# A change to a kernel

A Trainium2 kernel in raw Bass. Each change is traced through the code before it is run; then its result is given, and at the end why.

## The inputs

The reference program's inputs, by name, type and shape:

~~~text
x: float32 [2, 1024, 256]
ctx_1024: float32 [2, 77, 256]
mask_BxSxS2_bk1: bool [2, 1024, 77]
L0_attn_W_qkv: float32 [256, 3072]
L0_attn_W_o1: float32 [1024, 256]
L0_attn_W_o2: float32 [256, 256]
L0_attn_gamma: float32 [256]
L0_xattn_Wq: float32 [256, 256]
L0_xattn_bq: float32 [256]
L0_xattn_Wk: float32 [256, 256]
L0_xattn_bk: float32 [256]
L0_xattn_Wv: float32 [256, 256]
L0_xattn_bv: float32 [256]
L0_xattn_Wo: float32 [256, 256]
L0_xattn_bo: float32 [256]
L0_ffn_expert_sel: float32 [64, 256]
L0_ffn_keys: float32 [64, 256, 128]
L0_ffn_values: float32 [64, 128, 256]
~~~

## The kernel

This version passes the check below. Parts that the changes do not touch are left out, as marked.

~~~python
from contextlib import ExitStack
import numpy as np
import concourse.bass as bass
from concourse import mybir
F32 = mybir.dt.float32
F32R = mybir.dt.float32r
BF16 = mybir.dt.bfloat16
U32 = mybir.dt.uint32
I32 = mybir.dt.int32
U8 = mybir.dt.uint8
ALU = mybir.AluOpType
ACT = mybir.ActivationFunctionType
AX = mybir.AxisListType.X
P = 128
BATCH, SEQ, DIM = 2, 1024, 256
HEADS, DH = 16, 64
PAIRS = HEADS // 2
KT = DIM // P
TT = SEQ // P
HALF = 512
EPS = 1e-5
SK = 77
NEG = -3.0e38
DX = DIM // HEADS
CHUNK = 4
# ... lines 26 to 29 left out
def last_unit(half, m):
    return 2 * (CHUNK * (half + 1) - 1) + m
TILES_IN = BATCH * TT
# ... lines 33 to 41 stand in the diff
STEPS = UNITS + LAG
PROJ_AT = {1: 0, 3: 1, 5: 2, 7: 3, 11: 4, 15: 5}
XT_AT = {4: 0, 5: 1, 6: 2, 7: 3}
FIRST_PROJ_AT = {8: 0, 10: 1, 12: 2, 14: 3, 16: 4, 17: 5}
# ... lines 46 to 52 left out
def transpose_chunks():
    out, seen = [], {"dve": 0, "act": 0}
# ... lines 55 to 65 left out
def build_program(nc, t):
    ctx = ExitStack()
    with ctx:
        def sem(name):
            return ctx.enter_context(nc.semaphore(name))
        def sb_in(c, name, shape, dt=F32):
            return c.enter_context(nc.sbuf_tensor(name, shape, dt))
        ps = [ctx.enter_context(nc.psum_tensor(f"bank{i}", [P, HALF], F32)) for i in range(4, 8)]
        sc = ctx.enter_context(nc.psum_tensor("scores", [P, 4, HALF], F32))
        tb, ob, pj = ps[0:2], ps[2], ps[3]
        def proj_bank(j, first):
            return pj[:] if first or j in (0, 3) else sc[:, 2 * j - 1, :]
        ident = sb_in(ctx, "ident", [P, P])
# ... lines 79 to 81 left out
        mv = sb_in(ctx, "mv", [P, TT, 2])
        veps = sb_in(ctx, "veps", [P, TT])
        std = sb_in(ctx, "std", [P, TT])
        rstd = sb_in(ctx, "rstd", [P, TT])
# ... lines 86 to 113 left out
        ctx2 = ExitStack()
# ... lines 115 to 136 left out
        s_x1 = sem("s_x1"); s_st = sem("s_st")
        x1c = sb_in(ctx2, "x1c", [P, TT, DIM])
        maskc = sb_in(ctx2, "maskc", [P, TT, SK], U8)
        wx = sb_in(ctx2, "wx", [P, 4, KT, DIM])
        sel_w = sb_in(ctx2, "sel_w", [P, KT, EXPERTS])
        bqk = sb_in(ctx2, "bqk", [P, 2, KT])
# ... lines 143 to 167 stand in the diff
        qT = sb_in(m2, "qT", [P, KT, SEQ])
        sx = sb_in(m2, "sx", [P, SXBUFS, HEADS // 2, SK])
        mx = sb_in(m2, "mx", [P, 2, HEADS // 2])
        ptx = sb_in(m2, "ptx", [P, HEADS, HALF])
        kT = sb_in(m2, "kT", [P, KT, SK])
        kblk = sb_in(m2, "kblk", [P, KT, HEADS // 2, SK])
        itotal = sb_in(m2, "itotal", [P, 2, HALF])
        el = sb_in(m2, "el", [P, TT, EXPERTS])
        sel = sb_in(m2, "sel", [P, TT, EXPERTS])
# ... lines 177 to 219 stand in the diff
        s_kv = sem("s_kv"); s_kvd = sem("s_kvd")
        s_var2 = sem("s_var2"); s_std2 = sem("s_std2"); s_ln = sem("s_ln")
        s_tr2 = sem("s_tr2"); s_trv = sem("s_trv"); s_tra = sem("s_tra")
        s_q2 = sem("s_q2"); s_qd = sem("s_qd")
        s_sx = sem("s_sx"); s_mxx = sem("s_mxx"); s_sub = sem("s_sub"); s_ex = sem("s_ex")
        s_px = sem("s_px"); s_pxv = sem("s_pxv"); s_pxa = sem("s_pxa")
# ... lines 226 to 243 stand in the diff
        def pairs(eng, b, body):
            again = b < BATCH - 1
            with eng.Fori(0, PAIRS // 2 - 1) as it:
# ... lines 247 to 253 left out
        def evac_chunks(eng, name, PB, what, copy):
            for idx, (m, c, tiles, who, _) in enumerate(CHUNKS):
# ... lines 256 to 259 left out
                if m == "sums":
                    copy(inv_b[:], tb[idx % 2][:]).then_inc(s_ev[name], 1)
# ... lines 262 to 268 left out
        def taken(eng, name, b, u):
# ... lines 270 to 274 left out
            at = P * (i % CHUNK)
            dst = ptx[0:SK, 8 * m + 4 * j:8 * m + 4 * j + 4, at:at + P]
            src = tb[j][0:SK, :].rearrange("s (h q) -> s h q", h=4)
# ... lines 278 to 282 left out
        def _(sp):
# ... lines 284 to 288 left out
            def stack(PT, u):
                for which in range(2):
                    sp.wait_ge(s_lo, PT * 4 + 2 * (which + 1))
                    for hh in range(2):
                        for part in range(2):
                            rows = slice(64 * part + 32 * hh, 64 * part + 32 * hh + 32)
                            for buf, hl in ((qk_hi, 0), (qk_lo, 1)):
                                src = buf[rows, which, :].bitcast(F32)
                                if which == 0:
                                    at = 64 * hl + 32 * part
                                    sp.dma_start(stk[at:at + 32, u, hh, 0, :].bitcast(F32), src).then_inc(s_stk[u], 16)
                                else:
                                    for dup in range(2):
                                        at = 64 * dup + 32 * part
                                        sp.dma_start(stk[at:at + 32, u, hh, 1 + hl, :].bitcast(F32), src).then_inc(s_stk[u], 16)
# ... lines 304 to 318 left out
            for b in range(BATCH):
                def body(PB, pair, pair2, u, use, nxt, nxt2, first):
                    if nxt2:
                        sp.wait_ge(s_pj, (PB + 1) * 6)
                        load_w(pair2, u)
                    if nxt and first:
                        sp.wait_ge(s_rot, PB * 4 + 4)
# ... lines 326 to 338 stand in the diff
                sp.wait_ge(s_st, (b + 1) * 16)
# ... lines 340 to 372 stand in the diff
            def scale_wq(PT, u, use):
                pool.wait_ge(s_w[u], (use + 1) * 16)
                apart(pool)
                pool.tensor_scalar(wbuf[:, u, :, 0:P], wbuf[:, u, :, 0:P], DH ** -0.5, None, ALU.mult).then_inc(s_wq, 1)
            def rotate(PT):
                for j in range(4):
# ... lines 379 to 381 left out
                    pool.tensor_tensor(rot[:, j % 2], t1[:, j % 2], t2[:, j % 2], ALU.add).then_inc(s_rot, 1)
                    pool.wait_ge(s_rot, PT * 4 + j + 1)
                    pool.wait_ge(s_hi, PT * 4 + j + 1)
                    dst = slice(HALF * (j % 2), HALF * (j % 2 + 1))
                    pool.tensor_tensor(qk_lo[:, j // 2, dst], rot[:, j % 2], qk_hi[:, j // 2, dst].bitcast(F32),
                                       ALU.subtract).then_inc(s_lo, 1)
# ... lines 388 to 390 left out
            for b in range(BATCH):
                def body(PB, pair, pair2, u, use, nxt, nxt2, first):
                    if nxt:
                        rotate(PB + 1)
# ... lines 395 to 435 stand in the diff
                if j == 0:
                    pe.wait_ge(s_wq, PT + 1)
                    if first:
                        pe.wait_ge(s_xta, PT // PAIRS * 2 + 2)
                        pe.wait_ge(s_xtv, PT // PAIRS * 2 + 2)
# ... lines 441 to 452 left out
                else:
                    for i in range(4):
                        tt = 4 * (j - 4) + i
# ... lines 456 to 522 left out
            for b in range(BATCH):
                def body(PB, pair, pair2, u, use, nxt, nxt2, first):
                    at = FIRST_PROJ_AT if first else PROJ_AT
# ... lines 526 to 554 left out
                if b < BATCH - 1:
                    pe.wait_ge(s_v, (b + 1) * (2 * PAIRS) + 2)
                pe.wait_ge(s_ot, (b + 1) * (2 * PAIRS))
# ... lines 558 to 572 left out
                outputs(0)
                hidden_T(1, 1)
# ... lines 575 to 592 stand in the diff
                    for k in range(KT):
                        pe.matmul(tb[0][:, SK * m:SK * (m + 1)], wx[:, 1, k, P * m:P * (m + 1)], ctxT[:, k, :], start=k == 0, stop=k == KT - 1)
# ... lines 595 to 601 stand in the diff
                    for m in range(KT):
                        for k in range(KT):
# ... lines 604 to 649 left out
                for u in range(UX + LAG):
# ... lines 651 to 654 left out
                    if u in HEADS_OUT_AT:
                        head_out(*HEADS_OUT_AT[u], ob, pj)
                pe.wait_ge(s_sub, b * UX + UX)
# ... lines 658 to 691 stand in the diff
            def tile_keys(n, s):
                pe.wait_ge(s_xg, n + 1)
# ... lines 694 to 697 left out
            def tile_values(n, s):
                pe.wait_ge(s_h, n + 1)
                pe.matmul(sc[:, 2 + s % 2, 0:DIM], hT[:, s % 2, :], vsel[:, s % 2, :],
                          start=True, stop=True).then_inc(s_f2, 1)
# ... lines 702 to 718 left out
        def _(act):
            def exps(PB, n):
# ... lines 721 to 726 left out
                src = sc[:, 2 * (n % 2):2 * (n % 2) + 2, :].rearrange("p a b -> p (a b)")[:, 0:w]
# ... lines 728 to 750 left out
            for b in range(BATCH):
                def body(PB, pair, pair2, u, use, nxt, nxt2, first):
                    at = FIRST_PROJ_AT if first else PROJ_AT
# ... lines 754 to 769 left out
                def relu(c, m):
                    act.wait_ge(s_h1, b * 4 + 2 * c + m + 1)
                    act.activation(h1T[:, m, HALF * c:HALF * (c + 1)], sc[:, 2 * c + m, :], ACT.Relu).then_inc(s_h1a, 1)
# ... lines 773 to 778 left out
            def ln_and_transposes(b, k):
                act.wait_ge(s_var2, b * 2 + k)
                act.activation(std[:], veps[:], ACT.Sqrt).then_inc(s_std2, 1)
# ... lines 782 to 788 stand in the diff
                        act.wait_ge(s_sub, b * UX + u + 1)
# ... lines 790 to 794 left out
                act.activation(el[:], ob[:].rearrange("p (t e) -> p t e", t=TT), ACT.Exp, scale=-1.0).then_inc(s_el, 1)
            act.wait_ge(s_map, 1)
            act.wait_ge(s_keys, 16 * BATCH)
            def keys_of(n, s):
# ... lines 799 to 805 stand in the diff
                for i in range(8):
                    tile_in(it * 8 + i, i)
                    keys_of(it * 8 + (i + 1), i + 1)
            for n in range(MOE_TILES - 8, MOE_TILES):
# ... lines 810 to 815 stand in the diff
            def link(ins):
# ... lines 817 to 820 left out
            def ln_stats(src, tiles=range(TT)):
# ... lines 822 to 827 left out
                dve.tensor_scalar(veps[:], mv[:, :, 1], EPS, None, ALU.add).then_inc(s_var, 1)
# ... lines 829 to 838 left out
            def rope(PT, j, first):
# ... lines 840 to 842 left out
                cols = slice(HALF * (j % 2), HALF * (j % 2 + 1))
# ... lines 844 to 847 left out
            def row_max(PB, n):
# ... lines 849 to 851 left out
                src = sc[:, 2 * (n % 2):2 * (n % 2) + 2, :].rearrange("p a b -> p (a b)")[:, 0:w]
# ... lines 853 to 858 left out
            def out_T(PB, pair, g):
# ... lines 860 to 862 left out
                dst = oT[:, bass.ds(pair, 1), HALF * g:HALF * (g + 1)].rearrange("p o s -> p (o s)")
# ... lines 864 to 874 left out
            for b in range(BATCH):
                def body(PB, pair, pair2, u, use, nxt, nxt2, first):
                    at = FIRST_PROJ_AT if first else PROJ_AT
# ... lines 878 to 908 left out
                for h in range(2):
# ... lines 910 to 922 left out
                    last = dve.tensor_tensor(xb[:, half, :], xb[:, half, :], on[:, half], ALU.add)
                last.then_inc(s_x1, 1)
            steps = [0]
# ... lines 926 to 934 stand in the diff
                for i in range(TT):
                    last = dve.bn_aggr(mv[:, i, :], stats[:, i, :])
                then(last, b)
# ... lines 938 to 947 stand in the diff
                    dve.wait_ge(s_tr2, b * 8 + 4 * (k - 1) + 2 * h + 1)
# ... lines 949 to 965 stand in the diff
                dve.wait_ge(s_kv, b + 1)
# ... lines 967 to 977 left out
                for n in range(4):
                    h, m = n // 2, n % 2
                    dve.wait_ge(s_q2, b * 4 + n + 1)
                    dve.tensor_scalar(qT[:, m, HALF * h:HALF * (h + 1)], q_bank[n][:], bqk[:, 0, m:m + 1], DX ** -0.5,
                                      ALU.add, ALU.mult).then_inc(s_qd, 1)
                def score_max(u):
                    m = u % 2
                    dve.wait_ge(s_sx, b * UX + u + 1)
                    dve.tensor_reduce(mx[:, m, :].rearrange("p (j h) -> p j h", j=2),
                                      sc[:, 2 * m:2 * m + 2, 0:4 * SK].rearrange("p j (h k) -> p j h k", h=4),
                                      axis=AX, op=ALU.max).then_inc(s_mxx, 1)
                def score_shift(u):
# ... lines 990 to 993 left out
                    dve.tensor_tensor(sx[:, u % SXBUFS].rearrange("p (j h) k -> p j h k", j=2),
                                      sc[:, 2 * m:2 * m + 2, 0:4 * SK].rearrange("p j (h k) -> p j h k", h=4),
                                      mx[:, m, :].rearrange("p (j h) -> p j h", j=2).unsqueeze(3).to_broadcast([P, 2, 4, SK]),
                                      ALU.subtract).then_inc(s_sub, 1)
                def normalised(n, out, total):
# ... lines 999 to 1002 left out
                    dve.tensor_tensor(oTc[:, m, HALF * h:HALF * (h + 1)], out[:], itotal[:, n % 2], ALU.mult).then_inc(s_ovd, 1)
# ... lines 1004 to 1012 left out
                for i in range(4):
# ... lines 1014 to 1025 stand in the diff
                then(dve.reciprocal(sel[:], el[:]), b)
                for i in range(TT):
                    last = dve.max(top[:, i, :], sel[:, i, :])
                then(last, b)
# ... lines 1030 to 1054 stand in the diff
                ins.then_inc(s_md, 1)
# ... lines 1056 to 1085 stand in the diff
                e = dve.value_load(etile[0:1, bass.ds(n, 1)], min_val=0, max_val=EXPERTS - 1)
# ... lines 1087 to 1117 stand in the diff
    cos, sin = np.cos(ang).T.astype(np.float32), np.sin(ang).T.astype(np.float32)
# ... lines 1119 to 1136 stand in the diff
def layout(inputs):
    a = {k: np.asarray(v) for k, v in inputs.items()}
# ... lines 1139 to 1157 left out
def make(nc, arrays):
    t = {}
# ... lines 1160 to 1168 stand in the diff
    import concourse.bacc as bacc
    from concourse.bass_utils import run_bass_kernel_spmd
# ... lines 1171 to 1173 left out
    result = run_bass_kernel_spmd(nc, [{"in_" + k: v for k, v in arrays.items()}], core_ids=[0])
    return result.results[0]["out"].reshape(BATCH, SEQ, DIM)
~~~

## The check

Each version is built for the chip and then run in the instruction-level simulator with its race detector on. The run must end, and the outputs must be finite and agree with the reference within bounds. A version can fail by a data race, a semaphore race, a deadlock, NaN or inf, wrong values, a read of memory that it has not written, or a refusal by the build. The simulator fills memory that was never written with NaN and refuses most reads of bytes that still belong to an earlier tile. The race detector takes semaphore waits and drains, with what follows from them, as order. Queue order serves between TensorE's matmuls and transposes, except in the row-tile case below; on another engine it does not order a compute instruction's write after an earlier compute instruction's read, whatever the distance. It also counts as data races, when nothing orders them, two engines on one PSUM bank and 32-partition quadrant, reads included; two matmuls from different row tiles of one tiling mode into one bank and quadrant; and two Pool instructions in which different Q7 cores both read or both write the same 16 partitions, the cores being counted from each operand's start partition. A wait on an engine's compute instruction covers its earlier compute instructions. Most reads of SBUF or PSUM bytes last written under another tensor's name are refused, padding included.

## Change 1, to the kernel above

~~~diff
--- before.py
+++ after.py
@@ -33,9 +33,12 @@
 EXPERTS, TOPK = 64, 4
 NOTES = TT * TOPK
 HID = 128
-PLACES = BATCH * SEQ
 MOE_TILES = BATCH * SEQ * TOPK // P + EXPERTS
 RING = 8
+GROUP = 4
+ROW = DIM + 8
+ENTRIES = TILES_IN * TOPK
+ASSIGNED = BATCH * SEQ * TOPK
 UNITS = 2 * TT
 PROBS = 3
 LAG = 2
@@ -143,25 +146,24 @@
         bvo = sb_in(ctx2, "bvo", [P, 2, DIM])
         ctxT = sb_in(ctx2, "ctxT", [P, KT, SK])
         headm = sb_in(ctx2, "headm", [P, HEADS // 2])
-        x3 = sb_in(ctx2, "x3", [P, TT, DIM])
+        x3 = sb_in(ctx2, "x3", [P, TT, ROW])
         vz = sb_in(ctx2, "vz", [SK, HEADS, 2 * DX])
         onez = sb_in(ctx2, "onez", [SK, 2, 2 * DX])
         macc = sb_in(ctx2, "macc", [P, EXPERTS], BF16)
         tri_b = sb_in(ctx2, "tri_b", [P, P], BF16)
         ones_b = sb_in(ctx2, "ones_b", [P, P], BF16)
         iota_e = sb_in(ctx2, "iota_e", [P, EXPERTS])
-        tokid = sb_in(ctx2, "tokid", [P, TILES_IN])
+        tok4 = sb_in(ctx2, "tok4", [P, TILES_IN])
+        place_c = sb_in(ctx2, "place_c", [EXPERTS, 4, EXPERTS], BF16)
         x2 = sb_in(ctx2, "x2", [P, TILES_IN, DIM])
         keys = sb_in(ctx2, "keys", [P, EXPERTS, KT * HID])
         chose = sb_in(ctx2, "chose", [P, TILES_IN * TOPK, EXPERTS], BF16)
         expert = sb_in(ctx2, "expert", [P, TILES_IN * TOPK])
-        rank = sb_in(ctx2, "rank", [P, TILES_IN * TOPK])
         gate = sb_in(ctx2, "gate", [P, TILES_IN * TOPK])
-        rowidx = sb_in(ctx2, "rowidx", [P, MOE_TILES], U32)
-        etile = sb_in(ctx2, "etile", [P, MOE_TILES], I32)
-        yslot = sb_in(ctx2, "yslot", [P, TILES_IN * TOPK], U32)
-        slots = sb_in(ctx2, "slots", [P, NOTES], U32)
-        tokens = sb_in(ctx2, "tokens", [P, TT])
+        slots = sb_in(ctx2, "slots", [P, ENTRIES], U32)
+        tiles_b = sb_in(ctx2, "tiles_b", [EXPERTS, BATCH, P], BF16)
+        tiles_i = sb_in(ctx2, "tiles_i", [EXPERTS, 2, P], I32)
+        edge = sb_in(ctx2, "edge", [P, 2, EXPERTS])
         m2 = ExitStack()
         mbias = sb_in(m2, "mbias", [P, TT, SK], BF16)
         xTc = sb_in(m2, "xTc", [P, KT, SEQ])
@@ -177,43 +179,34 @@
         top = sb_in(m2, "top", [P, TT, 8])
         topi = sb_in(m2, "topi", [P, TT, 8], U32)
         mch = sb_in(m2, "mch", [P, TT, EXPERTS], BF16)
-        msum = sb_in(m2, "msum", [P, EXPERTS])
-        slotf = sb_in(m2, "slotf", [P, NOTES])
-        zeros = sb_in(m2, "zeros", [P, EXPERTS * PLACES // P])
+        place = sb_in(m2, "place", [P, TT, EXPERTS])
         m2.close()
         q_bank = [ob, pj, tb[0], tb[1]]
         oTc = xTc
+        xln = ptx[:, 4:8, :].rearrange("p a b -> p (a b)").rearrange("p (t d) -> p t d", t=TT)
         prod = ptx[:, 0:NOTES * EXPERTS // HALF, :].rearrange("p a b -> p (a b)").rearrange("p (n e) -> p n e", n=NOTES)
         m3 = ExitStack()
         vals = sb_in(m3, "vals", [P, EXPERTS, DIM])
-        prod3 = x1c[:, :, :].rearrange("p t d -> p (t d)").rearrange("p (n e) -> p n e", n=NOTES)
+        yin = vals[:, :, :].rearrange("p e d -> p (e d)").rearrange("p (t j d) -> p t j d", t=TILES_IN, j=TOPK)
         iota_t = sb_in(m3, "iota_t", [EXPERTS, MOE_TILES])
-        iota_pt = sb_in(m3, "iota_pt", [P, MOE_TILES])
         iota_ee = sb_in(m3, "iota_ee", [EXPERTS, P])
-        cnt = sb_in(m3, "cnt", [EXPERTS, P])
-        cnti = sb_in(m3, "cnti", [EXPERTS, 2, P], I32)
-        tiles_f = sb_in(m3, "tiles_f", [EXPERTS, P])
-        tiles_b = sb_in(m3, "tiles_b", [EXPERTS, P], BF16)
-        first = sb_in(m3, "first", [EXPERTS, P])
-        first_b = sb_in(m3, "first_b", [P, EXPERTS])
-        after = sb_in(m3, "after", [EXPERTS, 1])
-        begun = sb_in(m3, "begun", [EXPERTS, 2, MOE_TILES])
+        iota_j = sb_in(m3, "iota_j", [P, GROUP, TOPK])
+        begin_end = sb_in(m3, "begin_end", [EXPERTS, 4])
         owner = sb_in(m3, "owner", [EXPERTS, MOE_TILES])
-        blockf = sb_in(m3, "blockf", [EXPERTS, P])
-        block_i = sb_in(m3, "block_i", [MOE_TILES, 1], U32)
-        table_t = sb_in(m3, "table_t", [MOE_TILES, P])
-        ybase = sb_in(m3, "ybase", [P, TILES_IN * TOPK])
-        idxb = sb_in(m3, "idxb", [P, 2, RING], U32)
+        etile = sb_in(m3, "etile", [P, MOE_TILES], I32)
+        etile_f = sb_in(m3, "etile_f", [P, MOE_TILES])
+        mine = sb_in(m3, "mine", [P, GROUP, TOPK])
+        which = sb_in(m3, "which", [P, GROUP])
+        dest = sb_in(m3, "dest", [P, 2 * RING], U32)
         xin = x3
         xgT = sb_in(m3, "xgT", [P, 2, KT * P])
         ksel = sb_in(m3, "ksel", [P, 4, KT * HID])
         vsel = sb_in(m3, "vsel", [P, 2, DIM])
         hT = sb_in(m3, "hT", [P, 2, P])
-        ysb = sb_in(m3, "ysb", [P, 4, DIM])
+        ysb = x1c
         m3.close()
         ctx2.close()
         s_c2 = sem("s_c2")
-        s_zr = sem("s_zr"); s_zero = sem("s_zero")
         s_keys = sem("s_keys"); s_vals = sem("s_vals")
         s_x1c = sem("s_x1c"); s_mask = sem("s_mask"); s_ctx = sem("s_ctx")
         s_cd = sem("s_cd")
@@ -226,18 +219,20 @@
         s_ov = sem("s_ov"); s_tot = sem("s_tot"); s_ovd = sem("s_ovd")
         s_bo = sem("s_bo"); s_wox = sem("s_wox"); s_x2 = sem("s_x2")
         s_lg = sem("s_lg"); s_el = sem("s_el")
+        s_fill = sem("s_fill")
+        s_cnt = sem("s_cnt"); s_tiles = sem("s_tiles"); s_edge = sem("s_edge")
         s_mch = sem("s_mch"); s_rk = sem("s_rk"); s_slot = sem("s_slot")
-        s_x3d = sem("s_x3d"); s_scat = sem("s_scat")
-        s_c3 = sem("s_c3")
+        s_scat = sem("s_scat")
+        s_c3 = sem("s_c3"); s_own = sem("s_own")
         s_md = sem("s_md")
         s_m = sem("s_m"); s_mv = sem("s_mv"); s_map = sem("s_map")
-        s_blk = sem("s_blk"); s_tab = sem("s_tab")
-        s_idx = sem("s_idx"); s_g = [sem(f"s_g{i}") for i in range(RING)]
+        s_ld = [sem(f"s_ld{i}") for i in range(RING)]
         s_t3 = sem("s_t3"); s_xg = sem("s_xg")
+        s_dst = sem("s_dst"); s_dj = sem("s_dj")
         s_f1 = sem("s_f1"); s_h = sem("s_h"); s_f2 = sem("s_f2"); s_y = sem("s_y")
-        s_ys = [sem(f"s_ys{i}") for i in range(4)]
-        s_cg = [sem(f"s_cg{i}") for i in range(RING)]
-        s_comb = sem("s_comb"); s_out = sem("s_out")
+        s_ys = [sem(f"s_ys{i}") for i in range(RING)]
+        s_yin = [sem(f"s_yin{i}") for i in range(TILES_IN)]
+        s_acc = sem("s_acc"); s_comb = sem("s_comb"); s_out = sem("s_out")
         block = ctx.enter_context(nc.Block())
         def apart(eng):
             eng.sem_inc(s_apart, 1)
@@ -326,13 +321,15 @@
                         load([(xn, x_of(b + 1))], s_x)
                     if nxt:
                         stack(PB + 1, 1 - u)
+                    sp.dma_start(t["xs"][bass.ts(PB, MOE_TILES // (BATCH * PAIRS) * P), :].rearrange("(n p) c -> p n c", p=P),
+                                 t["blank"]).then_inc(s_fill, 16)
                 pairs(sp, b, body)
                 if b == BATCH - 1:
                     sp.wait_ge(s_exp, BATCH * PAIRS * UNITS)
                     apart(sp)
                     load([(wx[:], t["wx"]), (sel_w[:], t["sel_w"]), (bqk[:], t["bqk"]), (bvo[:], t["bvo"]),
                           (headm[:], t["headm"]), (tri_b[:], t["tri_b"]), (ones_b[:], t["ones_b"]), (iota_e[:], t["iota_e"]),
-                          (tokid[:], t["tokid"])], s_c2)
+                          (tok4[:], t["tok4"]), (place_c[:], t["place_c"])], s_c2)
                     load_sequence(0)
                 sp.wait_ge(s_x1, b + 1)
                 sp.dma_start(t["x1"][b].rearrange("(t p) d -> p t d", p=P), xb[:]).then_inc(s_st, 16)
@@ -340,33 +337,30 @@
                 apart(sp)
                 if b < BATCH - 1:
                     load([(xb[:], x_of(b + 1))], s_xr)
-            sp.wait_ge(s_zr, 1)
-            sp.dma_start(t["table"].rearrange("(p n) o -> p (n o)", p=P), zeros[:]).then_inc(s_zero, 16)
             for b in range(BATCH):
                 load([(keys[:, EXPERTS // BATCH * b:EXPERTS // BATCH * (b + 1), :],
                        t["keys"][:, EXPERTS // BATCH * b:EXPERTS // BATCH * (b + 1), :])], s_keys)
                 if b >= 1:
                     sp.wait_ge(s_x2, b)
                     load_sequence(b)
-                sp.wait_ge(s_ln, b * 2 + 2)
-                sp.dma_start(t["x3"][b].rearrange("(t p) d -> p t d", p=P), x3[:]).then_inc(s_x3d, 16)
-                sp.wait_ge(s_x3d, b * 16 + 16)
-                apart(sp)
             sp.wait_ge(s_slot, BATCH + 1)
-            sp.wait_ge(s_x3d, 16 * BATCH)
-            for dst, src in ((iota_t[:], t["iota_t"]), (iota_pt[:], t["iota_pt"]), (iota_ee[:], t["iota_ee"])):
+            for dst, src in ((iota_t[:], t["iota_t"]), (iota_ee[:], t["iota_ee"]), (iota_j[:], t["iota_j"])):
                 sp.dma_start(dst, src).then_inc(s_c3, 16)
             sp.dma_start(vals[:], t["vals"]).then_inc(s_vals, 16)
-            with sp.Fori(0, MOE_TILES // 4) as it:
-                for i in range(4):
-                    sp.wait_ge(s_y, it * 4 + (i + 1))
-                    sp.dma_start(t["yg"][bass.ts(it * 4 + i, P), :], ysb[:, i, :]).then_inc(s_ys[i], 16)
-            with sp.Fori(0, TILES_IN) as tt:
-                sp.wait_ge(s_comb, tt * TOPK + (TOPK + RING))
-                sp.dma_start(t["out"][bass.ts(tt, P), :], x2[:, bass.ds(tt, 1), :].rearrange("p o d -> p (o d)")).then_inc(s_out, 16)
+            sp.wait_ge(s_scat, 16 * ENTRIES)
+            def load_tile(n):
+                sp.dma_start(xin[:, n % RING, :], t["xs"][P * n:P * (n + 1), :]).then_inc(s_ld[n % RING], 16)
+            for n in range(MOE_TILES):
+                if n >= RING:
+                    sp.wait_ge(s_t3, n - RING + 1)
+                    sp.wait_ge(s_dst, (n - RING) // GROUP + 1)
+                load_tile(n)
+            sp.wait_ge(s_f2, MOE_TILES)
+            for s in range(RING):
+                sp.wait_ge(s_ys[s], 16 * (MOE_TILES // RING))
+            for i in range(TILES_IN):
+                sp.dma_start(yin[:, i], t["yg"][ASSIGNED // TILES_IN * i:ASSIGNED // TILES_IN * (i + 1), :].rearrange("(p j) d -> p j d", j=TOPK)).then_inc(s_yin[i], 16)
             sp.wait_ge(s_out, 16 * TILES_IN)
-            for i in range(4):
-                sp.wait_ge(s_ys[i], 16 * (MOE_TILES // 4))
             sp.wait_ge(s_st, 16 * BATCH)
         @block.gpsimd
         def _(pool):
@@ -395,41 +389,25 @@
                     if nxt2:
                         scale_wq(PB + 2, u, use + 1)
                 pairs(pool, b, body)
-            pool.wait_ge(s_st, 16 * BATCH)
-            pool.memset(zeros[:], 0.0).then_inc(s_zr, 1)
-            with pool.Fori(0, BATCH) as b:
+            for b in range(BATCH):
                 pool.wait_ge(s_ln, b * 2 + 1)
+                pool.wait_ge(s_c2, 16 * 10)
                 apart(pool)
                 pool.tensor_tensor(x1c[:], x1c[:], bvo[:, 1, :].unsqueeze(1).to_broadcast([P, TT, DIM]), ALU.add).then_inc(s_bo, 1)
-                pool.wait_ge(s_zero, 16)
+                pool.wait_ge(s_fill, 16 * BATCH * PAIRS)
                 pool.wait_ge(s_slot, b + 2)
-                apart(pool)
                 for i in range(NOTES):
-                    pool.indirect_dma_start(t["table"], bass.IndirectOffsetOnAxis(ap=slots[:, i:i + 1], axis=0),
-                                            tokens[:, i // TOPK:i // TOPK + 1], None).then_inc(s_scat, 16)
-                pool.wait_ge(s_scat, b * (16 * NOTES) + 16 * NOTES)
-            pool.wait_ge(s_scat, 16 * TILES_IN * TOPK)
-            pool.wait_ge(s_x3d, 16 * BATCH)
-            pool.wait_ge(s_blk, 1)
-            pool.indirect_dma_start(table_t[:], None, t["table"].rearrange("(n p) o -> n (p o)", p=P),
-                                    bass.IndirectOffsetOnAxis(ap=block_i[:], axis=0)).then_inc(s_tab, 16)
-            pool.wait_ge(s_map, 1)
-            def gather_ring(n, u, indices, src, free, arrived):
-                pool.tensor_copy(idxb[:, u], indices[:, bass.ts(n, RING)]).then_inc(s_idx, 1)
-                pool.wait_ge(s_idx, n + 1 + (MOE_TILES // RING if src is t["yg"] else 0))
-                for i in range(RING):
-                    if i % 4 == 0:
-                        pool.wait_ge(free, n * RING + i + 4)
-                        apart(pool)
-                    pool.indirect_dma_start(xin[:, i, :], None, src, bass.IndirectOffsetOnAxis(ap=idxb[:, u, i:i + 1], axis=0)).then_inc(arrived[i], 16)
-            with pool.Fori(0, MOE_TILES // (2 * RING)) as it:
-                for u in range(2):
-                    gather_ring(it * 2 + u, u, rowidx, t["x3"].rearrange("c n d -> (c n) d"), s_t3, s_g)
-            for i in range(4):
-                pool.wait_ge(s_ys[i], 16 * (MOE_TILES // 4))
-            with pool.Fori(0, TILES_IN * TOPK // (2 * RING)) as it:
-                for u in range(2):
-                    gather_ring(it * 2 + u, u, yslot, t["yg"], s_comb, s_cg)
+                    c = b * NOTES + i
+                    pool.indirect_dma_start(t["xs"], bass.IndirectOffsetOnAxis(ap=slots[:, c:c + 1], axis=0),
+                                            x3[:, i // TOPK, :], None).then_inc(s_scat, 16)
+            def scatter_rows(n, s):
+                if s % GROUP == 0:
+                    pool.wait_ge(s_dst, n // GROUP + 1)
+                pool.wait_ge(s_y, n + 1)
+                pool.indirect_dma_start(t["yg"], bass.IndirectOffsetOnAxis(ap=dest[:, s:s + 1], axis=0), ysb[:, s % RING, :], None,
+                                        bounds_check=ASSIGNED - 1, oob_is_err=False).then_inc(s_ys[s % RING], 16)
+            for n in range(MOE_TILES):
+                scatter_rows(n, n % (2 * RING))
         @block.tensor
         def _(pe):
             def proj(PT, u, j, first):
@@ -575,18 +553,18 @@
                 outputs(1)
                 if b < BATCH - 1:
                     pe.wait_ge(s_x1, b + 1)
-            pe.wait_ge(s_c2, 16 * 9)
-            def transpose_sequence(b, k):
+            pe.wait_ge(s_c2, 16 * 10)
+            def transpose_sequence(b, k, src):
                 pe.wait_ge(s_ln, b * 2 + k)
                 for h in range(2):
                     for kt in range(KT):
                         for i in range(CHUNK):
                             last = pe.transpose(sc[:, 2 * h + kt, P * i:P * (i + 1)],
-                                                x3[:, CHUNK * h + i, P * kt:P * (kt + 1)], ident[:])
+                                                src[:, CHUNK * h + i, P * kt:P * (kt + 1)], ident[:])
                         last.then_inc(s_tr2, 1)
                 pe.wait_ge(s_trv, b * 4 + 2 * k)
                 pe.wait_ge(s_tra, b * 4 + 2 * k)
-            with pe.Fori(0, BATCH) as b:
+            for b in range(BATCH):
                 pe.wait_ge(s_slot, b + 1)
                 pe.wait_ge(s_ctx, b * 16 + 16)
                 for m in range(KT):
@@ -595,7 +573,7 @@
                 for k in range(KT):
                     last = pe.matmul(tb[1][0:SK, 0:DIM], ctxT[:, k, :], wx[:, 2, k, :], start=k == 0, stop=k == KT - 1)
                 last.then_inc(s_kv, 1)
-                transpose_sequence(b, 1)
+                transpose_sequence(b, 1, xln)
                 for h in range(2):
                     if h == 1:
                         pe.wait_ge(s_kvd, b + 1)
@@ -658,34 +636,43 @@
                 project(0)
                 head_out(1, 1, tb[0], tb[1])
                 project(1)
-                transpose_sequence(b, 2)
+                transpose_sequence(b, 2, x3)
                 for i in range(TT):
                     for k in range(KT):
                         last = pe.matmul(ob[:, EXPERTS * i:EXPERTS * (i + 1)], xTc[:, k, P * i:P * (i + 1)], sel_w[:, k, :],
                                          start=k == 0, stop=k == KT - 1)
                 last.then_inc(s_lg, 1)
                 pe.wait_ge(s_mch, b + 1)
-                for i in range(TT):
-                    out = pj[:, EXPERTS * i:EXPERTS * (i + 1)]
-                    pe.matmul(out, tri_b[:], mch[:, i, :], start=True, stop=False)
-                    for j in range(i):
-                        pe.matmul(out, ones_b[:], mch[:, j, :], start=False, stop=False)
-                    last = pe.matmul(out, ones_b[:], macc[:], start=False, stop=True)
-                last.then_inc(s_rk, 1)
-            pe.wait_ge(s_slot, BATCH + 1)
-            pe.matmul(tb[0][0:EXPERTS, 0:P], macc[:], ones_b[:], start=True, stop=True).then_inc(s_m, 1)
-            pe.wait_ge(s_mv, 1)
-            pe.matmul(tb[1][0:EXPERTS, 0:P], tri_b[0:EXPERTS, 0:EXPERTS], tiles_b[:], start=True, stop=True)
-            pe.matmul(ob[:, 0:EXPERTS], tiles_b[:], tri_b[0:EXPERTS, 0:EXPERTS], start=True, stop=True).then_inc(s_m, 1)
-            pe.wait_ge(s_mv, 2)
-            pe.matmul(sc[:, 0, 0:P], owner[:], blockf[:], start=True, stop=True)
+                seen = [mch[:, i, :] for i in range(TT)] + ([macc[:]] if b else [])
+                for i, m in enumerate(seen):
+                    last = pe.matmul(tb[0][0:EXPERTS, 0:P], m, ones_b[:], start=i == 0, stop=i == len(seen) - 1)
+                last.then_inc(s_cnt, 1)
+                over = lambda m, n: m.unsqueeze(1).to_broadcast([m.shape[0], n, EXPERTS])
+                pe.matmul(pj[:], tri_b[:], mch[:].rearrange("p t e -> p (t e)"), start=True, stop=False)
+                for j in range(TT - 1):
+                    pe.matmul(pj[:, EXPERTS * (j + 1):], ones_b[:], over(mch[:, j, :], TT - 1 - j), start=False, stop=False)
+                if b:
+                    pe.matmul(pj[:], ones_b[:], over(macc[:], TT), start=False, stop=False)
+                pe.wait_ge(s_tiles, b + 1)
+                if b:
+                    edges = tb[1]
+                    pe.matmul(edges[:, 0:EXPERTS], tiles_b[:, 0, :], place_c[:, 1, :], start=True, stop=True)
+                    pe.matmul(edges[:, EXPERTS:2 * EXPERTS], tiles_b[:, 0, :], place_c[:, 2, :], start=True, stop=False)
+                    pe.matmul(edges[:, EXPERTS:2 * EXPERTS], tiles_b[:, 1, :], place_c[:, 0, :], start=False, stop=True).then_inc(s_edge, 1)
+                pe.matmul(pj[:], tiles_b[:, 0, :], over(place_c[:, 0, :], TT), start=False, stop=True).then_inc(s_rk, 1)
+            ends = ob[0:EXPERTS, 0:4]
+            strict, incl, ones = tri_b[0:EXPERTS, 0:EXPERTS], place_c[:, 3, :], ones_b[0:EXPERTS, 0:EXPERTS]
+            pe.matmul(ends[:, 0:1], strict, tiles_b[:, 0, 0:1], start=True, stop=True)
+            pe.matmul(ends[:, 1:2], incl, tiles_b[:, 0, 0:1], start=True, stop=True)
+            for c, upto in ((2, strict), (3, incl)):
+                pe.matmul(ends[:, c:c + 1], ones, tiles_b[:, 0, 0:1], start=True, stop=False)
+                last = pe.matmul(ends[:, c:c + 1], upto, tiles_b[:, 1, 0:1], start=False, stop=True)
+            last.then_inc(s_m, 1)
+            pe.wait_ge(s_own, 1)
             pe.matmul(sc[:, 1, 0:MOE_TILES], iota_ee[:], owner[:], start=True, stop=True).then_inc(s_m, 1)
-            pe.wait_ge(s_tab, 16)
-            pe.transpose(sc[:, 2, 0:MOE_TILES], table_t[:], ident[:]).then_inc(s_m, 1)
-            pe.sem_inc(s_t3, RING)
             pe.wait_ge(s_map, 1)
             def tile_T(n, s, use):
-                pe.wait_ge(s_g[s % RING], use * 16 + 16)
+                pe.wait_ge(s_ld[s % RING], use * 16 + 16)
                 for k in range(KT):
                     last = pe.transpose(tb[s % 2][:, P * k:P * (k + 1)], xin[:, s % RING, P * k:P * (k + 1)], ident[:])
                 last.then_inc(s_t3, 1)
@@ -782,7 +769,7 @@
                 for h in range(2):
                     act.wait_ge(s_tr2, b * 8 + 4 * (k - 1) + 2 * h + 2)
                     act.activation(xTc[:, 1, HALF * h:HALF * (h + 1)], sc[:, 2 * h + 1, :], ACT.Copy).then_inc(s_tra, 1)
-            with act.Fori(0, BATCH) as b:
+            for b in range(BATCH):
                 ln_and_transposes(b, 1)
                 for u in range(UX + LAG):
                     if u < UX:
@@ -799,7 +786,7 @@
                 e = act.value_load(etile[0:1, bass.ds(n, 1)], min_val=0, max_val=EXPERTS - 1)
                 act.activation(ksel[:, s % 4, :], keys[:, bass.ds(e, 1), :].rearrange("p o d -> p (o d)"), ACT.Copy)
             def tile_in(n, s):
-                act.wait_ge(s_t3, n + RING + 1)
+                act.wait_ge(s_t3, n + 1)
                 act.activation(xgT[:, s % 2, :], tb[s % 2][:, 0:KT * P], ACT.Copy).then_inc(s_xg, 1)
             keys_of(0, 0)
             with act.Fori(0, MOE_TILES // 8 - 1) as it:
@@ -810,6 +797,9 @@
                 tile_in(n, n)
                 if n + 1 < MOE_TILES:
                     keys_of(n + 1, n + 1)
+            for i in range(TILES_IN):
+                act.wait_ge(s_comb, i + 1)
+                act.dma_start(t["out"][P * i:P * (i + 1), :], x2[:, i, :]).then_inc(s_out, 16)
         @block.vector
         def _(dve):
             chain = [0]
@@ -926,9 +916,9 @@
             def then(ins, b):
                 steps[0] += 1
                 ins.then_inc(s_cd, 1)
-                dve.wait_ge(s_cd, b * CHAIN_PER_SEQUENCE + steps[0])
+                dve.wait_ge(s_cd, steps[0])
                 apart(dve)
-            def layer_norm(b, k, src):
+            def layer_norm(b, k, src, dst):
                 for i in range(TT):
                     last = dve.bn_stats(stats[:, i, :], src(i))
                 then(last, b)
@@ -938,10 +928,12 @@
                 dve.tensor_scalar(veps[:], mv[:, :, 1], EPS, None, ALU.add).then_inc(s_var2, 1)
                 dve.wait_ge(s_std2, b * 2 + k)
                 then(dve.reciprocal(rstd[:], std[:]), b)
-                dve.wait_ge(s_st, 16 * BATCH)
-                apart(dve)
+                if k == 1 and b == 0:
+                    dve.wait_ge(s_st, 16 * BATCH)
+                if k == 2 and b >= 1:
+                    dve.wait_ge(s_scat, b * (16 * NOTES))
                 for i in range(TT):
-                    last = dve.tensor_scalar(x3[:, i, :], src(i), mv[:, i, 0:1], rstd[:, i:i + 1], ALU.subtract, ALU.mult)
+                    last = dve.tensor_scalar(dst(i), src(i), mv[:, i, 0:1], rstd[:, i:i + 1], ALU.subtract, ALU.mult)
                 last.then_inc(s_ln, 1)
             def transposes_out(b, k):
                 for h in range(2):
@@ -949,17 +941,17 @@
                     dve.tensor_copy(xTc[:, 0, HALF * h:HALF * (h + 1)], sc[:, 2 * h, :]).then_inc(s_trv, 1)
             dve.wait_ge(s_x1, BATCH)
             apart(dve)
-            dve.wait_ge(s_c2, 16 * 9)
+            dve.wait_ge(s_c2, 16 * 10)
             dve.memset(vz[:], 0.0)
             for odd in range(2):
                 dve.memset(onez[:, odd, DX * odd:DX * (odd + 1)], 1.0)
                 dve.memset(onez[:, odd, DX * (1 - odd):DX * (2 - odd)], 0.0)
+            dve.memset(x3[:, :, DIM + 1 + TOPK:ROW], 0.0)
             dve.memset(macc[:], 0.0).then_inc(s_slot, 1)
-            with dve.Fori(0, BATCH) as b:
-                steps[0] = 0
+            for b in range(BATCH):
                 dve.wait_ge(s_x1c, b * 16 + 16)
                 apart(dve)
-                layer_norm(b, 1, lambda i: x1c[:, i, :])
+                layer_norm(b, 1, lambda i: x1c[:, i, :], lambda i: xln[:, i, :])
                 dve.wait_ge(s_mask, b * 16 + 16)
                 dve.tensor_scalar(mbias[:], maskc[:], NEG, None, ALU.mult)
                 transposes_out(b, 1)
@@ -1014,12 +1006,12 @@
                     if i == 2:
                         normalised(3, tb[0], tb[1])
                     dve.wait_ge(s_wox, b * 2 + i // 2 + 1)
-                    last = dve.tensor_tensor(x2[:, bass.ds(b * TT + 2 * i, 2), :], sc[:, i, :].rearrange("p (t d) -> p t d", t=2),
+                    last = dve.tensor_tensor(x2[:, b * TT + 2 * i:b * TT + 2 * i + 2, :], sc[:, i, :].rearrange("p (t d) -> p t d", t=2),
                                              x1c[:, 2 * i:2 * i + 2, :], ALU.add)
                 last.then_inc(s_x2, 1)
                 dve.wait_ge(s_x2, b + 1)
                 apart(dve)
-                layer_norm(b, 2, lambda i: x2[:, bass.ds(b * TT + i, 1), :].rearrange("p o d -> p (o d)"))
+                layer_norm(b, 2, lambda i: x2[:, b * TT + i, :], lambda i: x3[:, i, 0:DIM])
                 transposes_out(b, 2)
                 dve.wait_ge(s_el, b + 1)
                 then(dve.tensor_scalar(el[:], el[:], 1.0, None, ALU.add), b)
@@ -1030,25 +1022,43 @@
                 for i in range(TT):
                     last = dve.max_index(topi[:, i, :], top[:, i, :], sel[:, i, :])
                 then(last, b)
-                cols = bass.ts(b, NOTES)
+                cols = slice(NOTES * b, NOTES * (b + 1))
                 dve.tensor_copy(gate[:, cols].rearrange("p (t j) -> p t j", t=TT), top[:, :, 0:TOPK])
                 then(dve.tensor_copy(expert[:, cols].rearrange("p (t j) -> p t j", t=TT), topi[:, :, 0:TOPK]), b)
                 then(dve.tensor_tensor(chose[:, cols, :], iota_e[:, :].unsqueeze(1).to_broadcast([P, NOTES, EXPERTS]),
                                        expert[:, cols].unsqueeze(2).to_broadcast([P, NOTES, EXPERTS]), ALU.is_equal), b)
                 with nc.allow_low_precision(reason="sums of zeros and ones, exact in bfloat16"):
                     dve.tensor_reduce(mch[:], chose[:, cols, :].rearrange("p (t j) e -> p t e j", t=TT), axis=AX, op=ALU.add).then_inc(s_mch, 1)
-                dve.wait_ge(s_rk, b + 1)
+                dve.tensor_copy(x3[:, :, DIM:DIM + 1].rearrange("p t o -> p (t o)"), tok4[:, TT * b:TT * (b + 1)])
+                dve.tensor_copy(x3[:, :, DIM + 1:DIM + 1 + TOPK], expert[:, cols].rearrange("p (t j) -> p t j", t=TT))
+                dve.wait_ge(s_mch, b + 1)
+                if b == 0:
+                    with nc.allow_low_precision(reason="counts of at most eight, exact in bfloat16"):
+                        dve.tensor_reduce(macc[:], mch[:].rearrange("p t e -> p e t"), axis=AX, op=ALU.add)
+                dve.wait_ge(s_cnt, b + 1)
+                then(dve.tensor_scalar(tiles_i[:, 0], tb[0][0:EXPERTS, 0:P], float(P - 1), None, ALU.add), b)
+                then(dve.tensor_scalar(tiles_i[:, 1], tiles_i[:, 0], P.bit_length() - 1, None, ALU.arith_shift_right), b)
+                if b == 0:
+                    dve.tensor_copy(tiles_b[:, 0], tiles_i[:, 1]).then_inc(s_tiles, 1)
+                    dve.wait_ge(s_rk, b + 1)
+                    at = lambda i: pj[:, EXPERTS * i:EXPERTS * (i + 1)]
+                else:
+                    dve.tensor_tensor(tiles_b[:, 1], tiles_i[:, 1], tiles_b[:, 0], ALU.subtract).then_inc(s_tiles, 1)
+                    dve.wait_ge(s_edge, 1)
+                    then(dve.tensor_copy(edge[:], tb[1][:, 0:2 * EXPERTS].rearrange("p (c e) -> p c e", c=2)), b)
+                    dve.wait_ge(s_rk, b + 1)
+                    ranks = pj[:].rearrange("p (t e) -> p t e", t=TT)
+                    wide = lambda c: edge[:, c, :].unsqueeze(1).to_broadcast([P, TT, EXPERTS])
+                    then(dve.tensor_tensor(place[:], ranks, wide(0), ALU.is_ge), b)
+                    then(dve.tensor_tensor(place[:], place[:], wide(1), ALU.mult), b)
+                    then(dve.tensor_tensor(place[:], ranks, place[:], ALU.add), b)
+                    at = lambda i: place[:, i, :]
                 for i in range(TT):
-                    last = dve.tensor_tensor(prod[:, TOPK * i:TOPK * (i + 1), :], chose[:, bass.ds(b * NOTES + TOPK * i, TOPK), :],
-                                             pj[:, EXPERTS * i:EXPERTS * (i + 1)].unsqueeze(1).to_broadcast([P, TOPK, EXPERTS]), ALU.mult)
+                    last = dve.tensor_tensor(prod[:, TOPK * i:TOPK * (i + 1), :], chose[:, b * NOTES + TOPK * i:b * NOTES + TOPK * (i + 1), :],
+                                             at(i).unsqueeze(1).to_broadcast([P, TOPK, EXPERTS]), ALU.mult)
                 then(last, b)
-                dve.tensor_reduce(msum[:], mch[:].rearrange("p t e -> p e t"), axis=AX, op=ALU.add)
-                then(dve.tensor_reduce(rank[:, cols], prod[:], axis=AX, op=ALU.add), b)
-                dve.tensor_tensor(macc[:], macc[:], msum[:], ALU.add)
-                then(dve.scalar_tensor_tensor(slotf[:], expert[:, cols], float(PLACES), rank[:, cols], ALU.mult, ALU.add), b)
-                dve.tensor_copy(tokens[:], tokid[:, bass.ts(b, TT)])
-                dve.tensor_copy(slots[:], slotf[:]).then_inc(s_slot, 1)
-            assert steps[0] == CHAIN_PER_SEQUENCE, steps
+                with nc.allow_low_precision(reason="one whole number below 2**24 and zeros, exact"):
+                    dve.tensor_reduce(slots[:, cols], prod[:], axis=AX, op=ALU.add).then_inc(s_slot, 1)
             made = [0]
             def do(ins):
                 made[0] += 1
@@ -1056,30 +1066,14 @@
                 dve.wait_ge(s_md, made[0])
             dve.wait_ge(s_c3, 16 * 3)
             dve.wait_ge(s_m, 1)
-            do(dve.tensor_copy(cnt[:], tb[0][0:EXPERTS, 0:P]))
-            do(dve.tensor_scalar(cnti[:, 0], cnt[:], float(P - 1), None, ALU.add))
-            do(dve.tensor_scalar(cnti[:, 1], cnti[:, 0], P.bit_length() - 1, None, ALU.arith_shift_right))
-            dve.tensor_copy(tiles_f[:], cnti[:, 1])
-            dve.tensor_copy(tiles_b[:], cnti[:, 1]).then_inc(s_mv, 1)
+            do(dve.tensor_copy(begin_end[:], ob[0:EXPERTS, 0:4]))
+            do(dve.tensor_scalar(owner[:], iota_t[:], begin_end[:, 1:2], None, ALU.is_ge))
+            do(dve.scalar_tensor_tensor(owner[:], iota_t[:], begin_end[:, 0:1], owner[:], ALU.is_ge, ALU.subtract))
+            do(dve.scalar_tensor_tensor(owner[:], iota_t[:], begin_end[:, 3:4], owner[:], ALU.is_ge, ALU.subtract))
+            dve.scalar_tensor_tensor(owner[:], iota_t[:], begin_end[:, 2:3], owner[:], ALU.is_ge, ALU.subtract).then_inc(s_own, 1)
             dve.wait_ge(s_m, 2)
-            dve.tensor_copy(first_b[:], ob[:, 0:EXPERTS])
-            do(dve.tensor_copy(first[:], tb[1][0:EXPERTS, 0:P]))
-            do(dve.tensor_tensor(after[:], first[:, 0:1], tiles_f[:, 0:1], ALU.add))
-            dve.tensor_scalar(begun[:, 0], iota_t[:], first[:, 0:1], None, ALU.is_ge)
-            do(dve.tensor_scalar(begun[:, 1], iota_t[:], after[:, 0:1], None, ALU.is_ge))
-            do(dve.scalar_tensor_tensor(blockf[:], iota_ee[:], float(PLACES // P), first[:], ALU.mult, ALU.subtract))
-            dve.tensor_tensor(owner[:], begun[:, 0], begun[:, 1], ALU.subtract).then_inc(s_mv, 1)
-            dve.wait_ge(s_m, 3)
-            dve.tensor_tensor(block_i[:], sc[:, 0, 0:1], iota_pt[:, 0:1], ALU.add).then_inc(s_blk, 1)
-            dve.tensor_copy(etile[:], sc[:, 1, 0:MOE_TILES])
-            for q in range(BATCH):
-                cols = slice(NOTES * q, NOTES * (q + 1))
-                do(dve.tensor_tensor(prod3, chose[:, cols, :], first_b[:, :].unsqueeze(1).to_broadcast([P, NOTES, EXPERTS]), ALU.mult))
-                do(dve.tensor_reduce(ybase[:, cols], prod3, axis=AX, op=ALU.add))
-            do(dve.scalar_tensor_tensor(ybase[:], ybase[:], float(P), rank[:], ALU.mult, ALU.add))
-            do(dve.tensor_copy(yslot[:], ybase[:]))
-            dve.wait_ge(s_m, 4)
-            do(dve.tensor_copy(rowidx[:], sc[:, 2, 0:MOE_TILES]))
+            dve.tensor_copy(etile_f[:], sc[:, 1, 0:MOE_TILES])
+            do(dve.tensor_copy(etile[:], sc[:, 1, 0:MOE_TILES]))
             dve.sem_inc(s_map, 1)
             dve.wait_ge(s_vals, 16)
             def hidden(n, s):
@@ -1087,31 +1081,42 @@
                 dve.tensor_copy(vsel[:, s % 2, :], vals[:, bass.ds(e, 1), :].rearrange("p o d -> p (o d)"))
                 dve.wait_ge(s_f1, n + 1)
                 dve.tensor_scalar(hT[:, s % 2, :], sc[:, s % 2, 0:P], 0.0, None, ALU.max).then_inc(s_h, 1)
+            def destinations(g):
+                r = GROUP * g % RING
+                c = GROUP * g % (2 * RING)
+                for s in range(r, r + GROUP):
+                    dve.wait_ge(s_ld[s], 16 * (GROUP * g // RING + 1))
+                dve.tensor_tensor(mine[:], xin[:, r:r + GROUP, DIM + 1:DIM + 1 + TOPK],
+                                  etile_f[:, GROUP * g:GROUP * (g + 1)].unsqueeze(2).to_broadcast([P, GROUP, TOPK]), ALU.is_equal).then_inc(s_dj, 1)
+                dve.wait_ge(s_dj, 3 * g + 1)
+                dve.tensor_tensor(mine[:], mine[:], iota_j[:], ALU.mult).then_inc(s_dj, 1)
+                dve.wait_ge(s_dj, 3 * g + 2)
+                dve.tensor_reduce(which[:], mine[:], axis=AX, op=ALU.add).then_inc(s_dj, 1)
+                dve.wait_ge(s_dj, 3 * g + 3)
+                dve.tensor_tensor(dest[:, c:c + GROUP], which[:], xin[:, r:r + GROUP, DIM:DIM + 1].rearrange("p s o -> p (s o)"),
+                                  ALU.add).then_inc(s_dst, 1)
             def result(n, s):
                 dve.wait_ge(s_f2, n + 1)
-                if not isinstance(n, int) or n >= 4:
-                    dve.wait_ge(s_ys[s % 4], (n - s % 4) * 4)
-                dve.tensor_copy(ysb[:, s % 4, :], sc[:, 2 + s % 2, 0:DIM]).then_inc(s_y, 1)
-            for n in range(5):
-                hidden(n, n)
+                if n >= RING:
+                    dve.wait_ge(s_ys[s % RING], 16 * (n // RING))
+                dve.tensor_copy(ysb[:, s % RING, :], sc[:, 2 + s % 2, 0:DIM]).then_inc(s_y, 1)
+            for n in range(MOE_TILES + 1):
+                if n < MOE_TILES:
+                    if n % GROUP == 0:
+                        destinations(n // GROUP)
+                    hidden(n, n)
                 if n >= 1:
                     result(n - 1, n - 1)
-            with dve.Fori(0, (MOE_TILES - 8) // 8) as it:
-                for i in range(8):
-                    hidden(it * 8 + 5 + i, 5 + i)
-                    result(it * 8 + 4 + i, 4 + i)
-            for n in range(MOE_TILES - 3, MOE_TILES + 1):
-                if n < MOE_TILES:
-                    hidden(n, n)
-                result(n - 1, n - 1)
-            dve.sem_inc(s_comb, RING)
-            with dve.Fori(0, TILES_IN * TOPK // RING) as it:
-                for i in range(RING):
-                    dve.wait_ge(s_cg[i], it * 16 + 16)
-                    row = x2[:, bass.ds(it * (RING // TOPK) + i // TOPK, 1), :].rearrange("p o d -> p (o d)")
-                    dve.scalar_tensor_tensor(row, xin[:, i, :], gate[:, bass.ds(it * RING + i, 1)], row, ALU.mult, ALU.add).then_inc(s_comb, 1)
-                    dve.wait_ge(s_comb, it * RING + (i + 1 + RING))
-CHAIN_PER_SEQUENCE = 16
+            for i in range(TILES_IN):
+                dve.wait_ge(s_yin[i], 16)
+                for j in range(TOPK):
+                    c = TOPK * i + j
+                    step = dve.scalar_tensor_tensor(x2[:, i, :], yin[:, i, j, :], gate[:, c:c + 1], x2[:, i, :], ALU.mult, ALU.add)
+                    if j < TOPK - 1:
+                        step.then_inc(s_acc, 1)
+                        dve.wait_ge(s_acc, (TOPK - 1) * i + j + 1)
+                    else:
+                        step.then_inc(s_comb, 1)
 def constants():
     inv = (1.0 / 10000.0 ** (np.arange(0, DH, 2, dtype=np.float32) / DH)).astype(np.float32)
     ang = np.arange(SEQ, dtype=np.float32)[:, None] * inv[None, :]
@@ -1119,18 +1124,23 @@
     bf = np.dtype("bfloat16")
     eye = np.eye(P, dtype=np.float32)
     i = np.arange(P)
+    n = np.arange(EXPERTS)
+    strict, here = (n[:, None] < n[None, :]).astype(np.float32), np.eye(EXPERTS, dtype=np.float32)
     return {
         "cos": np.ascontiguousarray(np.tile(cos, (4, 1))),
         "sin": np.ascontiguousarray(np.concatenate([sin, sin, -sin, -sin])),
         "ident": eye,
         "tri_b": (i[:, None] < i[None, :]).astype(bf),
         "ones_b": np.ones((P, P), bf),
-        "tokid": (P * np.arange(TILES_IN)[None, :] + i[:, None]).astype(np.float32),
+        "tok4": (TOPK * (P * np.arange(TILES_IN)[None, :] + i[:, None])).astype(np.float32),
+        "blank": np.tile(np.r_[np.zeros(DIM), ASSIGNED, -np.ones(TOPK), np.zeros(ROW - DIM - 1 - TOPK)].astype(np.float32),
+                         (P, MOE_TILES // (BATCH * PAIRS), 1)),
+        "place_c": np.stack([P * strict, P * (strict + here), P * (1 - strict - here), strict + here], axis=1).astype(bf),
+        "iota_j": np.tile(np.arange(TOPK, dtype=np.float32), (P, GROUP, 1)),
         "headm": (i[:, None] // DX == np.arange(HEADS // 2)[None, :]).astype(np.float32),
         "iota_e": np.tile(np.arange(EXPERTS, dtype=np.float32), (P, 1)),
         "iota_t": np.tile(np.arange(MOE_TILES, dtype=np.float32), (EXPERTS, 1)),
         "iota_ee": np.tile(np.arange(EXPERTS, dtype=np.float32)[:, None], (1, P)),
-        "iota_pt": (P * np.arange(MOE_TILES)[None, :] + i[:, None]).astype(np.float32),
         "ident_b": eye.astype(bf),
         "causal_b": np.where(i[None, :] > i[:, None], np.float32(NEG), np.float32(0)).astype(bf),
     }
@@ -1160,9 +1170,8 @@
     for name, arr in arrays.items():
         t[name] = nc.dram_tensor("in_" + name, arr.shape, mybir.dt.from_np(arr.dtype), kind="ExternalInput").ap()
     t["x1"] = nc.dram_tensor("x1", (BATCH, SEQ, DIM), F32, kind="Internal").ap()
-    t["x3"] = nc.dram_tensor("x3_rows", (BATCH, SEQ, DIM), F32, kind="Internal").ap()
-    t["table"] = nc.dram_tensor("table", (EXPERTS * PLACES, 1), F32, kind="Internal").ap()
-    t["yg"] = nc.dram_tensor("yg", (MOE_TILES * P, DIM), F32, kind="Internal").ap()
+    t["xs"] = nc.dram_tensor("xs", (MOE_TILES * P, ROW), F32, kind="Internal").ap()
+    t["yg"] = nc.dram_tensor("yg", (ASSIGNED, DIM), F32, kind="Internal").ap()
     t["out"] = nc.dram_tensor("out", (BATCH * SEQ, DIM), F32, kind="ExternalOutput").ap()
     build_program(nc, t)
 def kernel(**inputs):
~~~

### Trace

1. The diff, hunk by hunk.
- Constants: PLACES goes. GROUP=4, ROW=264, ENTRIES=64 and ASSIGNED=8192 come. MOE_TILES = 64+64 = 128.
- ctx2 buffers: x3 widens to [P,8,264]; tok4, place_c, tiles_b, tiles_i and edge are new; slots holds 64 columns; rank, rowidx, yslot and tokens go.
- m2: zeros goes, place comes, and xln becomes a view of ptx[:,4:8].
- m3: yin is a view of vals, ysb is x1c, and mine, which, dest, etile_f are new.
- Semaphores: s_fill, s_cnt, s_tiles, s_edge, s_own, s_ld, s_dst, s_dj, s_yin, s_acc.
- SP: blank fill of xs, static tile loads, yin loads.
- Pool: row scatters into xs, result scatters into yg.
- PE: counts in tb[0], ranks in pj, edges in tb[1], ends in ob.
- ACT: `s_t3` offset removed, output DMAs added.
- DVE: loops over b unrolled, new placement, owner, destinations and combine.
- Constants and DRAM: blank, place_c, iota_j, xs, yg.

2. Fill. `bass.ts(PB, MOE_TILES // (BATCH * PAIRS) * P)` covers 8*128 = 1024 rows for each of 16 values of PB, so 16384 rows, all of xs. The source is [128,8,264], equal to the rearranged destination. Pool waits `s_fill, 16 * BATCH * PAIRS` = 256, the full total, before any scatter. Closed.

3. s_c2: the list now has ten loads, and all three waits say 16*10. Closed.

4. Is every byte of a scattered row written? Columns 0..255 come from layer_norm 2, 256 from tok4, 257..260 from expert, 261..263 from `memset(x3[:, :, DIM + 1 + TOPK:ROW], 0.0)`. Pool waits `s_slot, b + 2`, and that increment sits on the last DVE instruction of the sequence, so it covers the copies. For b=1, x3 is rewritten after `s_scat >= 512`; only the 32 scatters of b=0 can supply that count, since those of b=1 need s_slot 3. Closed.

5. That memset now precedes the wait `s_st >= 32`, which used to stand before each write of x3. Can x3 share bytes with xb, which the store is still reading? The placement of xb is in left-out lines. Neighbours in allocation order, headm (loaded after s_exp) and vz (memset at the same point), are written without s_st, which makes an overlap less likely. place_c adds 512 bytes and x3 256 to the region that is loaded early, and what lies beyond is also left out. No fault is shown; this remains open.

6. xln: ptx[:,4:8] is 2048 floats = 8*256. Its first write follows `s_st >= 32` and s_x1. Both evacuators of the transposes wait s_tr2 before ptx is overwritten by probabilities. prod uses ptx[:,0:4], disjoint. At b=1 the PE's reads of ptx for b=0 lie behind `normalised`, on which DVE already waited. Closed.

7. Ranks. `tri_b` as stationary operand counts earlier partitions; ones with mch[:,j] is added to columns 64(j+1).. for j=0..6; macc is added at b=1. The first matmul has start=True over all 512 columns, so the bits it clears are its own and the rest accumulate, as the Trainium skill's PSUM page describes. The last, K=64, adds 128*sum of tiles of earlier experts. K=64 and K=128 are different tiling modes, and both sit on row 0. Closed.

8. Is macc right? At b=0 it is the sum over eight tiles of mch, at most 8 per entry, exact in bf16. PE reads it only at b=1, after s_mch 2, whose DVE instruction follows the macc write. mch is rewritten at b=1 only after DVE waited s_rk 1. Closed.

9. tb[0] counts: DVE reads it after s_cnt, then s_tiles; PE next writes tb[0] after s_slot 2, or at the end after s_map. edges in tb[1]: the second start clears bits when the first column group is already finished; the third matmul accumulates on the second. DVE copies after s_edge. Meanwhile PE writes pj, another bank. No bank conflict.

10. Placement at b=1. pj holds rank + 128*start0. edge 0 is 128*end0; a rank at or past it gains 128*(tiles0 of later experts) + 128*(tiles1 of earlier ones). That equals 128*total0 + 128*start1 + (rank − 128*tiles0[e]). tiles1 is the total ceiling less tiles0. The used tiles sum to at most 128. Closed.

11. Owner. ends columns are begin0, end0, begin1, end1. Four steps give (t>=b1) − (t>=e1) + (t>=b0) − (t>=e0). Each `do` waits s_md; the last raises s_own. In ob the group c=2 is finished before the start of c=3 clears bits. ob's old reader, the ACT Exp, lies behind s_el, then s_mch. iota_ee arrives before s_own, because DVE waited s_c3 48. Closed.

12. m3 over m2. SP loads iota_t and vals after `s_slot >= 3`, which sits on the last reduce of prod. The PE `ends` matmuls that may still run read tiles_b, place_c, tri_b, ones_b, all in ctx2. DVE's own m3 writes follow s_c3, thus s_slot. Closed.

13. xin ring. SP waits `s_scat, 16 * ENTRIES` = 1024, then loads tiles 0..7. Tile 8 waits s_t3 1 and s_dst 1; tile 67 waits s_t3 60 and s_dst 14 + 1 = 15; tile 127 waits s_t3 120 and s_dst 119//4+1 = 30. PE waits s_ld use*16+16. For g=2 DVE waits 16*(8//8+1) = 32 on slots 0..3. Slot reuse needs both readers finished. With the credit removed, ACT's `s_t3 >= n + 1` matches one increment per tile.

14. Destinations. s_dj counts three per group: 3g+1, +2, +3. The next write of which follows a wait on a later DVE instruction than its reader. dest has 16 columns; before group g, results 4g−8..4g−5 waited for scatters 4g−16..4g−13. For g=4 these are tiles 0..3, exactly the columns rewritten. Blank rows give 8192+0 > 8191 and are skipped by the bounds check; real rows give 4*token+j, unique. Closed.

15. Is there a wait cycle? destinations(g) needs load 4g+3, which needs s_t3 4g−4 and group g−2, both earlier work. result(n) needs the scatter of n−8, whose s_y and s_dst exist. No cycle. s_ys[s] for use u+1 starts only after s_y, which follows the wait for use u, so no increments mix.

16. yin overwrites vals after s_f2 128; PE's last f2 waited s_h, which covers the vsel copies. yg is read after all s_ys reach 256, and all 8192 rows were written. yin[:,i] takes rows 512i+4p+j, matching gate column 4i+j. s_acc totals 3i+j+1 match three increments per i. ACT stores after s_comb i+1; SP waits s_out 256.

17. Operands. DVE takes at most one PSUM input in each new instruction; bf16 and integer reductions stand under allow_low_precision. Broadcast moving operands carry 64*(7−j) or 512 columns, within a bank. Unrolled value_load calls grow to 128 on DVE; register reuse is the builder's matter. Steps no longer reset, and the wait uses steps[0] alone, consistent with Python loops over b. SBUF: m3 loses ysb and many maps, m2 loses zeros; growth elsewhere is small.

18. No printed line gives a fault. The riskiest new accesses are the dest and xin reuse, closed by `dve.wait_ge(s_ys[s % RING], 16 * (n // RING))` and `sp.wait_ge(s_dst, ...)`. What remains open is the early x3 memset and the shifted early loads against a layout that is left out; failing there would be a data race. The forecast is a pass.

Verdict before the run: it passes the check (chance of passing: 70 in 100).

### Result

The version passed the check. It also gave the right result on a Trainium2 chip.

## Why change 1 passed

A near version failed with a data race:

~~~text
RaceCondition: Single-core race (core 0)
READ(mch) without proper synchronization with prior op WRITE(mch) which is DVE instruction #1012, but this READ is only synchronized with DVE instructions through #1011.
Prior Instruction I-9128 : DVE TensorReduce out=[dt.bfloat16@mch_set:[[512, 128], [1, 512]]] in=[dt.bfloat16@chose_set:[[4096, 128], [256, 8], [1, 64], [64, 4]]] op=AluOpType.add axis=AxisListType.X  update:S[s_mch]++1
Current Instruction I-9129 : DVE TensorReduce out=[dt.bfloat16@macc_set:[[64, 128], [1, 64]]] in=[dt.bfloat16@mch_set:[[512, 128], [1, 64], [64, 8]]] op=AluOpType.add axis=AxisListType.X 
~~~

From that version to this one (the hunks that bear on the fault; 2 others are left out):

~~~diff
--- before.py
+++ after.py
@@ -1034,9 +1030,10 @@
                 with nc.allow_low_precision(reason="sums of zeros and ones, exact in bfloat16"):
                     dve.tensor_reduce(mch[:], chose[:, cols, :].rearrange("p (t j) e -> p t e j", t=TT), axis=AX, op=ALU.add).then_inc(s_mch, 1)
+                dve.tensor_copy(x3[:, :, DIM:DIM + 1].rearrange("p t o -> p (t o)"), tok4[:, TT * b:TT * (b + 1)])
+                dve.tensor_copy(x3[:, :, DIM + 1:DIM + 1 + TOPK], expert[:, cols].rearrange("p (t j) -> p t j", t=TT))
+                dve.wait_ge(s_mch, b + 1)
                 if b == 0:
                     with nc.allow_low_precision(reason="counts of at most eight, exact in bfloat16"):
                         dve.tensor_reduce(macc[:], mch[:].rearrange("p t e -> p e t"), axis=AX, op=ALU.add)
-                dve.tensor_copy(x3[:, :, DIM:DIM + 1].rearrange("p t o -> p (t o)"), tok4[:, TT * b:TT * (b + 1)])
-                dve.tensor_copy(x3[:, :, DIM + 1:DIM + 1 + TOPK], expert[:, cols].rearrange("p (t j) -> p t j", t=TT))
                 dve.wait_ge(s_cnt, b + 1)
                 then(dve.tensor_scalar(tiles_i[:, 0], tb[0][0:EXPERTS, 0:P], float(P - 1), None, ALU.add), b)
~~~

The easiest place to break is the new sum at b == 0. `dve.tensor_reduce(macc[:], ...)` reads `mch`, which the VectorE reduce carrying `.then_inc(s_mch, 1)` writes shortly before. In this version `dve.wait_ge(s_mch, b + 1)` stands between them; at b == 0 it asks for 1, exactly that reduce's increment.

In the near version the wait is absent and the two `x3` copies come after the macc reduce. Its message names the adjacent pair: I-9128 writes `mch` and updates `s_mch`, I-9129 reads `mch` into `macc`. The READ is ordered only through DVE instruction #1011, while the write is #1012. The printed hunk moves the copies up and adds the wait.

The deciding rule is that a VectorE read of data written earlier on VectorE needs a completion wait or an explicit drain. It comes from the message, and the Trainium skill's VectorE page agrees: the DRAIN after an op does not make such a read safe. That page also measures that one intervening op removes the stale read on trn2, but the detector counts only waits and drains, so the moved copies alone would not give it order. The near version was not run on a chip, so whether `mch` would be read stale there is not shown.

The trace in hindsight. The forecast was right. Step 8 came nearest to the deciding place, but covered only part of it: it checked PE's read of `macc` and the rewrite of `mch` at b=1, and left out DVE's own read of `mch` at b=0, which `dve.wait_ge(s_mch, b + 1)` orders. Steps 13 to 16 recount correctly: tile 67 waits s_t3 60 and s_dst 15, tile 127 waits 120 and 30, and s_ys reaches 256. Step 5 rested on left-out layout lines; the pass settles its doubt about the early `x3` memset and the shifted early loads for the check. Step 17 left register reuse to the builder and formed no space total; the build accepted both.

To carry over. When a change adds a VectorE instruction that reads what another VectorE instruction has just written, find the completion wait on the writer or on a later VectorE compute instruction, or the explicit drain, that stands before the read; queue order or an intervening copy does not count as order for the detector.
